# A change to a kernel

A Trainium2 kernel in raw Bass. Each change is traced through the code before it is run; then its result is given, and at the end why.

## The inputs

From the reference program:

~~~python
kernel_name = 'mk_flamingo_gated_d1_seqx_r2_8a8de3'
~~~

The reference program's inputs, by name, type and shape:

~~~text
x: float32 [8, 224, 2048]
ctx_1024: float32 [8, 750, 512]
mask_SxS2_ff0: float32 [224, 750]
g_xattn: float32 [1]
g_ffn: float32 [1]
L0_ffn_Wq: float32 [64, 2048]
L0_ffn_Wr: float32 [48, 64]
L0_ffn_aux_keys: float32 [512, 64]
L0_ffn_aux_values: float32 [512, 2048]
L0_ffn_Wvd: float32 [128, 2048]
L0_ffn_Wvu: float32 [2048, 128]
L0_ffn_Wu1: float32 [512, 2048]
L0_ffn_bu1: float32 [512]
L0_ffn_Wu2: float32 [1, 512]
L0_ffn_bu2: float32 [1]
L0_ffn_gate_w1: float32 []
L0_ffn_gate_bias: float32 []
L0_ffn_log_rel: float32 [512]
~~~

## The kernel

This version passes the check below. Parts that the changes do not touch are left out, as marked.

~~~python
from contextlib import ExitStack
import concourse.bass as bass
from concourse import mybir
ALU = mybir.AluOpType
ACT = mybir.ActivationFunctionType
AX = mybir.AxisListType
F32 = mybir.dt.float32
BF16 = mybir.dt.bfloat16
BATCH, SEQ, HID = 8, 224, 2048
CTX, CDIM = 750, 512
HEADS, KV = 32, 8
REP = HEADS // KV
D = HID // HEADS
GW = REP * D
TOP = 128
REST = SEQ - TOP
QUAD = TOP // REP
NB = REST // QUAD
NCH = 6
# ... lines 20 to 23 left out
GROUPS = BATCH * KV
PAIRS = GROUPS // 2
UNITS = REP + NB
# ... lines 27 to 29 left out
KC = HID // 128
# ... lines 31 to 34 left out
STAGE_SLOTS = 3
# ... lines 36 to 43 left out
RING = 3
def high(ap):
    return ap.bitcast(BF16)[..., 1::2]
# ... lines 47 to 50 left out
def evacs_before(n, on_dve):
    whole, part = divmod(n, UNITS)
    return sum(whole + (1 if m < part else 0) for m in range(UNITS) if evac_on_dve(m) == on_dve)
def flamingo_block(nc, x_top, x_rest, k_t, v_rows, mask, g_x, av_t, wvd_t, w1_t, wq_t, wr, wr_rows_in, keys_t, log_rel, b1, w2, wvu_t,
                   scalars, spill, out):
    with ExitStack() as ctx:
        def sb(name, shape, dt=F32):
            return ctx.enter_context(nc.sbuf_tensor(name, shape, dt))
        def pb(name, shape):
            return ctx.enter_context(nc.psum_tensor(name, shape, F32))
        def sem(name):
            return ctx.enter_context(nc.semaphore(name))
        ident = sb("ident", [128, 128])
        ones = sb("ones", [128, 128])
        tanh_gx = sb("tanh_gx", [128, 1])
        stats_top = sb("stats_top", [128, 4, 6])
# ... lines 67 to 72 stand in the diff
        ln_rstd = sb("ln_rstd", [128, 1 + NB])
        ln_eps = sb("ln_eps", [128, 1 + NB])
        ln_eighth = sb("ln_eighth", [128, 1 + NB])
        ln_minus = sb("ln_minus", [128, 1 + NB])
        ln_neg = sb("ln_neg", [128, 1 + NB])
        ln_scale = sb("ln_scale", [128, 1 + NB])
        ln_bias = sb("ln_bias", [128, 1 + NB])
        neg_max = sb("neg_max", [128, 4, 1])
        r_den = sb("r_den", [128, UNITS])
# ... lines 82 to 111 left out
        def carve(phase, shape, dt=F32):
# ... lines 113 to 116 left out
            at = used[phase]
# ... lines 118 to 128 left out
        xa = carve("keep", [128, BATCH, HID])
# ... lines 130 to 137 left out
        mask_sb = carve("attention", [128, 1 + NB, CTX])
# ... lines 139 to 142 left out
        xn_rest = carve("attention", [128, NB, KV * D])
        k_raw = carve("attention", [128, 2, CTX])
        k_lo = carve("attention", [128, 2, CTX], BF16)
# ... lines 146 to 148 left out
        q_t = carve("attention", [128, 2, 2, UNITS, 128], BF16)
        xb = carve("attention", [128, 3, NB, KV * D])
# ... lines 151 to 168 left out
        psum = pb("psum", [128, 8, 512])
        flat_ps = psum[:, :, :].rearrange("p b n -> p (b n)")
        mix_ps = psum[:, 6:8, :]
        def score_at(n):
            return 0 if n % 2 == 0 else 2 * 512 - MID
        def score_cols(n, main):
            if n % 2 == 0:
                return slice(0, MAIN) if main else slice(MAIN, CTX)
            return slice(MID, CTX) if main else slice(0, MID)
# ... lines 178 to 183 left out
        consts_set = sem("consts_set")
        ident_ready = sem("ident_ready")
        pads_zero = sem("pads_zero")
        v_ones_set = sem("v_ones_set")
# ... lines 188 to 193 stand in the diff
        rest_summed = sem("rest_summed")
        rest_gathered = sem("rest_gathered")
        rest_merged = sem("rest_merged")
        rest_spread = sem("rest_spread")
        top_merged = sem("top_merged")
        ln_ve_done = sem("ln_ve_done")
        ln_rstd_done = sem("ln_rstd_done")
        ln_scale_done = sem("ln_scale_done")
        ln_done = sem("ln_done")
        top_normed = sem("top_normed")
        rest_normed = sem("rest_normed")
        spilled = [sem(f"spilled{i}") for i in range(3)]
        k_loaded = [sem("k_loaded0"), sem("k_loaded1")]
        v_loaded = [sem("v_loaded0"), sem("v_loaded1")]
        k_split = sem("k_split")
        v_hi_done = sem("v_hi_done")
        v_split = sem("v_split")
        q_turned = sem("q_turned")
        q_hi_done = sem("q_hi_done")
        q_split = sem("q_split")
        scored = sem("scored")
# ... lines 215 to 281 left out
        def place(k):
            window, m = divmod(k, UNITS)
            return window, m
        def turned_slot(n):
            u, m = n // UNITS % 2, n % UNITS
            if m < REP:
                return m % 2, (0 if u == 0 else 5) + m // 2
# ... lines 289 to 294 stand in the diff
            else:
                eng.wait_ge(evac_a, evacs_before(n + 1, False))
        def rows_of(t):
            return xa[:, t, :] if t < BATCH else x2b[:, t - BATCH, :]
# ... lines 299 to 306 left out
        TAIL_BANKS = {(TILES - 2, 0): 7, (TILES - 2, 1): 0, (TILES - 2, 2): 1, (TILES - 2, 3): 3,
# ... lines 308 to 313 left out
        def _(sp):
            def load_rest(b):
                sp.dma_start(xb[:, b % 3], x_rest[b]).then_inc(rest_loaded[b % 3], 16)
            def load_top(b):
                sp.dma_start(xa[:, b, :], x_top[b]).then_inc(top_loaded[b], 16)
            def load_k(g):
                for part in range(2):
                    sp.dma_start(k_raw[D * part:D * part + D, g % 2, :], k_t[g]).then_inc(k_loaded[g % 2], 16)
            def load_v(g):
                sp.dma_start(v_raw[:, g % 2], v_rows[g].rearrange("p (c d) -> p c d", c=NCH)).then_inc(v_loaded[g % 2], 16)
            def gather_rest(b):
                sp.wait_ge(rest_summed, b + 1)
# ... lines 326 to 332 stand in the diff
                sp.wait_ge(x_added, KV * (b + 1))
                for r in range(REP):
                    for j in range(NB):
# ... lines 336 to 346 stand in the diff
            load_rest(1)
            for i in range(4):
                sp.dma_start(w1_raw[:, 4 * i:4 * i + 4, :], w1_t[i]).then_inc(w1_loaded[i], 16)
            sp.dma_start(wq_raw, wq_t).then_inc(weights_loaded, 16)
            for dst, src in ((wr_t[:, :], wr), (wr_rows[:, :], wr_rows_in), (scal, scalars), (keys_aug[0:BOT, :], keys_t)):
                sp.dma_start(dst[:], src).then_inc(small_loaded, 16)
            sp.wait_ge(pads_set, 1)
            sp.dma_start(keys_aug[BOT:BOT + 1, :], log_rel).then_inc(rel_loaded, 16)
            sp.dma_start(rk_aug[BOT:BOT + 1, :], log_rel).then_inc(rel_loaded, 16)
            for window in range(GROUPS):
                b, g = window // KV, window % KV
                if window + 2 < GROUPS:
                    sp.wait_ge(v_split, window + 1)
                    load_v(window + 2)
                    sp.wait_ge(scored, UNITS * (window + 1))
# ... lines 362 to 366 left out
                if g == 0 and b + 1 < BATCH and b > 0:
                    if b >= 2:
                        sp.wait_ge(spilled[(b + 1) % 3], 16 * REP * NB * ((b - 2) // 3 + 1))
# ... lines 370 to 374 left out
            def load_piece(i):
                slot = i % STAGE_SLOTS
                sp.dma_start(av_stage[:, slot], av_t[i]).then_inc(v2_loaded[slot], 16)
                sp.dma_start(wvd_stage[:, slot], wvd_t[i]).then_inc(v2_loaded[slot], 16)
            for b in (BATCH - 2, BATCH - 3):
                sp.wait_ge(spilled[b % 3], 16 * REP * NB * (b // 3 + 1))
            sp.dma_start(wvu, wvu_t).then_inc(wvu_loaded, 16)
            sp.wait_ge(scored, NU)
            sp.dma_start(b1_rows, b1).then_inc(rows_loaded, 16)
            sp.dma_start(w2_rows, w2).then_inc(rows_loaded, 16)
# ... lines 385 to 387 left out
            sp.wait_ge(spilled[(BATCH - 1) % 3], 16 * REP * NB * ((BATCH - 1) // 3 + 1))
            for i in range(STAGE_SLOTS, KC // 2):
                sp.wait_ge(v2_piece, i - STAGE_SLOTS + 1)
                load_piece(i)
                if i - STAGE_SLOTS in (0, 2, 4):
                    u = (i - STAGE_SLOTS) // 2
                    sp.dma_start(x2b[:, u, :], spill[128 * u:128 * u + 128]).then_inc(x2_loaded[u], 16)
            sp.wait_ge(v2_piece, KC // 2)
            for i in range(3, B_TILES):
                sp.dma_start(x2b[:, i, :], spill[128 * i:128 * i + 128]).then_inc(x2_loaded[i], 16)
            for u in ORDER[:-1]:
                sp.wait_ge(y_added, parts_before(u, 4))
                sp.dma_start(out[u], rows_of(u)).then_inc(out_stored, 16)
            u = ORDER[-1]
            for n in range(2):
                sp.wait_ge(y_added, parts_before(u, 2 * n + 2))
                sp.dma_start(out[u, :, 1024 * n:1024 * n + 1024], rows_of(u)[:, 1024 * n:1024 * n + 1024]).then_inc(out_stored, 16)
            sp.wait_ge(out_stored, 16 * (TILES + 1))
        @block.gpsimd
        def _(pool):
            pool.memset(ident[:, :], 0.0).then_inc(consts_set, 1)
            pool.wait_ge(consts_set, 1)
            pool.affine_select(out=ident[:, :], in_=ident[:, :], compare_op=ALU.not_equal, fill=1.0,
                               base=0, pattern=[[-1, 128]], channel_multiplier=1).then_inc(ident_ready, 1)
            pool.memset(ln_half[:, :], -0.5)
            pool.memset(ln_eps[:, :], EPS)
            pool.memset(ln_eighth[:, :], float(D) ** -0.5)
            pool.memset(ln_minus[:, :], -1.0)
            pool.memset(half_col[:, :], -0.5)
            pool.memset(eps_col[:, :], EPS)
            pool.memset(minus_one[:, :], -1.0)
# ... lines 419 to 440 stand in the diff
                ins.then_inc(small_step, 1)
                pool.wait_ge(small_step, steps[0])
            def root2(first, last):
                cols = slice(first, last)
# ... lines 445 to 452 stand in the diff
                if 0 <= n < NU:
                    evac_wait(pool, n)
# ... lines 455 to 475 stand in the diff
                    pool.tensor_tensor(w1_lo[:, i, :], w1_raw[:, i, :], high(w1_raw[:, i, :]), ALU.subtract).then_inc(w1_split, 1)
                if window == GROUPS - 2 and m == 4:
                    root2(0, EARLY)
                if m == 0 and 20 <= window < 22:
                    i = window - 20
                    pool.wait_ge(wq_hi_done, 1)
                    pool.tensor_tensor(wq_cat[:, 8 * i:8 * i + 8, BOT:2 * BOT], wq_raw[:, 8 * i:8 * i + 8, :], wq_cat[:, 8 * i:8 * i + 8, 0:BOT],
                                       ALU.subtract).then_inc(wq_split, 1)
# ... lines 484 to 486 left out
            small(pool.tensor_tensor(ga[:, :], rstd_all[:, :], rstd_all[:, :], ALU.mult))
            pool.tensor_tensor(log_var[:, :], ga[:, :], mv_all[:, :, 1], ALU.mult).then_inc(log_in_done, 1)
# ... lines 489 to 493 left out
            pool.tensor_tensor(base_bias[:, :], gb[:, :], minus_one[:, :], ALU.mult).then_inc(base_ready, 1)
# ... lines 495 to 497 left out
            pool.tensor_tensor(wvu_lo, wvu, high(wvu), ALU.subtract).then_inc(wvu_split, 1)
# ... lines 499 to 506 left out
            for tiles in GATES:
                cols = slice(tiles[0], tiles[-1] + 1)
                pool.wait_ge(dotted, tiles[-1] + 1)
                small(pool.tensor_scalar(ga[:, cols], learned[:, cols], scal[:, 3:4], -1.0, ALU.add, ALU.mult))
                sigmoid(cols)
                small(pool.tensor_scalar(gb[:, cols], ga[:, cols], 2.5 / (TAU_HIGH - TAU_LOW), None, ALU.mult))
                small(pool.tensor_tensor(ga[:, cols], gb[:, cols], norm_var[:, cols], ALU.add))
                small(pool.tensor_scalar(gb[:, cols], ga[:, cols], 0.0, 1.0, ALU.max, ALU.min))
                small(pool.tensor_scalar(ga[:, cols], gb[:, cols], scal_neg[:, 1:2], scal_neg[:, 2:3], ALU.mult, ALU.add))
                sigmoid(cols)
                small(pool.tensor_scalar(gb[:, cols], ga[:, cols], EARLY_EXIT, None, ALU.is_ge))
                small(pool.tensor_tensor(aux_scale[:, cols], ga[:, cols], gb[:, cols], ALU.mult))
                pool.wait_ge(weighed, tiles[-1] + 1)
                small(pool.tensor_tensor(gb[:, cols], wsum_all[:, cols], minus_one[:, cols], ALU.pow))
                small(pool.tensor_tensor(ga[:, cols], gb[:, cols], aux_scale[:, cols], ALU.mult))
                pool.tensor_scalar(aux_scale[:, cols], ga[:, cols], tanh_gf[:, 0:1], None, ALU.mult).then_inc(gate_ready, len(tiles))
# ... lines 523 to 550 stand in the diff
                if 0 <= n < NU and not evac_on_dve(n):
                    act.wait_ge(turned, n + 1)
                    act.activation(p_sb[:, n % RING, :], flat_ps[:, turned_at(n):turned_at(n) + CW], ACT.Copy).then_inc(evac_a, 1)
                n = k + 4
                if 0 <= n < NU:
                    act.wait_ge(maxed, n + 1)
                    act.activation(s_sb[:, n % RING, 0:CTX], s_sb[:, n % RING, 0:CTX], ACT.Exp, bias=neg_max[:, n % 4, :],
                                   scale=-1.0).then_inc(exped, 1)
                g = window + 1
                if m == 0 and 0 <= g < GROUPS:
                    act.wait_ge(v_loaded[g % 2], 16 * (g // 2 + 1))
                    if g >= 2:
                        act.wait_ge(valued, UNITS * (g - 1))
                    else:
# ... lines 565 to 576 stand in the diff
                if window == 2 and m == 2:
                    act.wait_ge(small_loaded, 64)
                    act.activation(tanh_gf[:, :], scal[:, 0:1], ACT.Tanh).then_inc(gf_tanh, 1)
                if window == 3 and m == 2:
                    act.wait_ge(weights_loaded, 16)
                    act.activation(wq_cat[:, :, 0:BOT], wq_raw, ACT.Copy).then_inc(wq_hi_done, 1)
                if window % KV == 5 and m in (4, 5, 6) and window >= 0 and later < BATCH:
                    norm_rest(later, m - 4)
                if k in (NU - 4, NU - 3):
                    round_h(0, k - (NU - 4))
            def base(u):
                act.wait_ge(base_ready, 1)
                act.activation(rows_of(u), rows_of(u), ACT.Identity, bias=base_bias[:, u:u + 1],
                               scale=base_scale[:, u:u + 1]).then_inc(base_done, 1)
            def query_lo(t):
# ... lines 592 to 594 left out
                act.activation(q_tmp, psum[BOT:2 * BOT, 3, 0:128], ACT.Copy).then_inc(q_half, 1)
# ... lines 596 to 598 left out
            def weigh(t):
                act.wait_ge(selected, t + 1)
                act.activation(w_rows, w_rows, ACT.Exp, bias=neg_top[:, :], accum_out=wsum_all[:, t:t + 1]).then_inc(weighed, 1)
            def copy_w(t):
                act.wait_ge(w_turned, t + 1)
                act.activation(w_t, psum[:, 6, :].rearrange("p (m n) -> p m n", m=4), ACT.Copy).then_inc(w_t_ready, 1)
            def round_z(t):
                act.wait_ge(z_summed, t + 1)
                act.activation(z_cat[:, t, 0, :], psum[:, 6, 0:128], ACT.Copy).then_inc(z_ready, 1)
# ... lines 608 to 611 left out
            act.wait_ge(spilled[(BATCH - 3) % 3], 16 * REP * NB * ((BATCH - 3) // 3 + 1))
            act.activation(g_rows[0:RDIM, :], psum[0:RDIM, 5, :], ACT.Copy, scale=float(RDIM) ** -0.5).then_inc(rk_ready, 1)
            act.activation(keys_aug[0:BOT, :], keys_aug[0:BOT, :], ACT.Copy, scale=float(BOT) ** -0.5).then_inc(tables_ready, 1)
            round_h(1, 1)
            act.wait_ge(route_summed, 1)
            act.activation(rk_aug[0:BOT, :], psum[0:BOT, 4, :], ACT.Copy).then_inc(tables_ready, 1)
            round_h(1, 2)
            query_lo(0)
            for t in range(1, TILES):
                if t + 1 <= TILES:
                    round_h(t, 3)
                if t == 1:
                    act.wait_ge(v2_piece, KC // 2)
                    act.activation(v2, psum[:, 6, :].rearrange("p (m n) -> p m n", m=4), ACT.Copy).then_inc(v2_ready, 1)
# ... lines 626 to 630 left out
                if t == LOG_STEP:
                    act.wait_ge(log_in_done, 1)
                    act.activation(log_var[:, :], log_var[:, :], ACT.Ln, bias=1.0).then_inc(log_var_done, 1)
# ... lines 634 to 636 left out
                if bases:
                    base(bases[0])
                if t + 1 < TILES:
                    round_h(t + 1, 1)
                if t == 1:
                    act.wait_ge(spilled[(BATCH - 1) % 3], 16 * REP * NB * ((BATCH - 1) // 3 + 1))
                round_z(t - 1)
                if len(bases) > 1:
                    base(bases[1])
                if t + 1 < TILES:
                    round_h(t + 1, 2)
                weigh(t)
            gelu(TILES - 1)
            copy_w(TILES - 1)
            round_z(TILES - 1)
# ... lines 652 to 665 stand in the diff
                    elif turn < 2 + NB:
# ... lines 667 to 673 stand in the diff
                pair = g // 2
                half, turn = turned_slot(n)
# ... lines 676 to 684 stand in the diff
                    cols = score_cols(n, True)
                    kk = high(k_raw[:, g % 2, cols]) if i == 0 else k_lo[:, g % 2, cols]
                    pe.matmul(flat_ps[:, score_at(n) + cols.start:score_at(n) + cols.stop], q_t[:, pair % 2, half, turn, :], kk,
                              start=(i == 0), stop=(i == 1))
            def score_mid(n):
                g = n // UNITS
                half, turn = turned_slot(n)
                if n >= 1:
                    pe.wait_ge(maxed, n)
                for i in range(2):
                    cols = score_cols(n, False)
                    kk = high(k_raw[:, g % 2, cols]) if i == 0 else k_lo[:, g % 2, cols]
                    mm = pe.matmul(flat_ps[:, score_at(n) + cols.start:score_at(n) + cols.stop], q_t[:, g // 2 % 2, half, turn, :], kk,
                                   start=(i == 0), stop=(i == 1))
                mm.then_inc(scored, 1)
            def turn_main(n):
# ... lines 701 to 705 left out
                for c in main_chunks(n):
                    at = turned_at(n) + c * 128
                    pe.transpose(flat_ps[:, at:at + 128], s_sb[:, n % RING, c * 128:(c + 1) * 128], ident[:, :])
            def turn_mid(n):
                if n >= 1:
                    evac_wait(pe, n - 1)
                for c in mid_chunks(n):
                    at = turned_at(n) + c * 128
                    mm = pe.transpose(flat_ps[:, at:at + 128], s_sb[:, n % RING, c * 128:(c + 1) * 128], ident[:, :])
                mm.then_inc(turned, 1)
            def value(n):
                g, m = n // UNITS, n % UNITS
                u = g % 2
                if m == 0:
# ... lines 720 to 726 stand in the diff
                for c in range(NCH):
                    rows = chunk_rows(c)
                    hi = high(p_sb[0:rows, n % RING, c * 128:(c + 1) * 128])
                    pe.matmul(o, hi, v_hi[0:rows, u, c, :], start=(c == 0), stop=False, skip_group_check=True)
                    pe.matmul(o[:, 0:D], hi, v_lo[0:rows, u, c, :], start=False, stop=False, skip_group_check=True)
                pe.wait_ge(p_split, n + 1)
                for c in range(NCH):
                    rows = chunk_rows(c)
                    lo = p_lo[0:rows, n % RING, c * 128:(c + 1) * 128]
                    mm = pe.matmul(o, lo, v_hi[0:rows, u, c, :], start=False, stop=(c == NCH - 1), skip_group_check=True)
                mm.then_inc(valued, 1)
            def turn_h(t, j):
# ... lines 739 to 743 left out
                for k in range(4):
                    mm = pe.transpose(psum[:, j % 2, k * 128:(k + 1) * 128], h_rows[:, j % 2, k * 128:(k + 1) * 128], ident[:, :])
                mm.then_inc(h_turned, 1)
            def sum_wide(t, j, halves=range(2)):
# ... lines 748 to 753 left out
                for kk in range(2 * halves[0], 2 * halves[-1] + 2):
                    k = 4 * j + kk
                    for n, (h, w) in enumerate(((h_hi, high(w1_raw[:, k, :])), (h_hi, w1_lo[:, k, :]), (h_lo, high(w1_raw[:, k, :])))):
                        mm = pe.matmul(psum[:, 2, :], h[:, j, kk, :], w, start=(k == 0 and n == 0), stop=(k == KC - 1 and n == 2))
                if 1 in halves:
                    mm.then_inc(w1_quarter, 1)
            def sum_query(t, j):
# ... lines 761 to 766 left out
                    pe.wait_ge(q_ready, t)
                for kk in range(4):
                    k = 4 * j + kk
                    for n, h in enumerate((h_hi, h_lo)):
# ... lines 771 to 776 stand in the diff
                    turn_main(k + 2)
                    turn_mid(k + 2)
                if 0 <= k + 5 < NU:
                    score_main(k + 5)
                if k >= 0:
                    value(k)
                if k in (NU - 4, NU - 3):
                    turn_h(0, k - (NU - 4))
                if k == NU - 2:
# ... lines 786 to 793 stand in the diff
                    for kk in range(2):
                        for m in range(4):
                            mm = pe.matmul(psum[:, 6, m * 128:(m + 1) * 128], av_stage[:, i % STAGE_SLOTS, kk, m * 128:(m + 1) * 128],
                                           wvd_stage[:, i % STAGE_SLOTS, kk, :], start=(i == 0 and kk == 0 and m == 0),
                                           stop=(i == KC // 2 - 1 and kk == 1), skip_group_check=True)
                    mm.then_inc(v2_piece, 1)
            def aux_part(t, i):
# ... lines 801 to 809 left out
                bank = TAIL_BANKS.get((u, n), 7)
# ... lines 811 to 821 left out
                cols = slice(512 * n, 512 * n + 512)
                for first, (z, w) in enumerate(((0, high(wvu[:, cols])), (0, wvu_lo[:, cols]), (1, high(wvu[:, cols])))):
                    mm = pe.matmul(aux_ps(u, n), z_cat[:, u, z, :], w, start=(first == 0), stop=(first == 2))
                mm.then_inc(aux_summed, 1)
            def turn_w(t):
# ... lines 827 to 831 left out
                for m in range(4):
                    mm = pe.transpose(psum[:, 6, m * 128:(m + 1) * 128], w_rows[:, m * 128:(m + 1) * 128], ident[:, :])
                mm.then_inc(w_turned, 1)
            def sum_z(t):
                pe.wait_ge(w_t_ready, t + 1)
                for m in range(4):
                    mm = pe.matmul(psum[:, 6, 0:128], v2[:, m, :], w_t[:, m, :], start=(m == 0), stop=(m == 3))
                mm.then_inc(z_summed, 1)
            def route(t):
# ... lines 841 to 847 left out
                pe.matmul(psum[:, 5, :], q_aug, keys_aug, start=True, stop=True).then_inc(routed, 1)
# ... lines 849 to 853 left out
            pe.matmul(psum[0:RDIM, 5, :], wr_t[:, :], keys_aug[0:BOT, :], start=True, stop=True).then_inc(rk_summed, 1)
# ... lines 855 to 858 left out
            pe.matmul(psum[0:BOT, 4, :], wr_rows[:, :], g_rows[0:RDIM, :], start=True, stop=True).then_inc(route_summed, 1)
            pe.wait_ge(x_added, GROUPS)
# ... lines 861 to 871 left out
            for t in range(1, TILES):
# ... lines 873 to 897 left out
                if t == LOG_STEP:
                    pe.wait_ge(log_summed, 1)
                    pe.matmul(psum[:, 7, 0:1], ones[:, :], log_sum[:, 0:1], start=True, stop=True).then_inc(mean_summed, 1)
# ... lines 901 to 914 left out
        @block.vector
        def _(dve):
            dve.memset(s_sb[:, :, CTX:CW], 0.0).then_inc(pads_zero, 1)
            dve.memset(v_hi[:, :, :, :], 1.0).then_inc(v_ones_set, 1)
# ... lines 919 to 925 stand in the diff
                    ins.then_inc(top_summed, 1)
            def rest_stats(b, j):
                if j == 0:
                    dve.wait_ge(rest_loaded[b % 3], 16 * (b // 3 + 1))
                ins = dve.bn_stats(stats_rest[:, j, :], xb[:, b % 3, j, :])
                if j == NB - 1:
                    ins.then_inc(rest_summed, 1)
            def merge_top(b):
# ... lines 934 to 949 stand in the diff
                b, slot = g // KV, g % KV
                o = mix_ps[:, g % 2, 0:UNITS * (D + 1)].rearrange("p (m e) -> p m e", m=UNITS)
                if units[0] == 0:
                    dve.wait_ge(valued, UNITS * (g + 1))
                    inverse = mix_ps[:, g % 2, 512 - UNITS:512]
                    dve.reciprocal(inverse, o[:, :, D]).then_inc(den_done, 1)
                    dve.wait_ge(den_done, 2 * g + 1)
                    dve.tensor_scalar(r_den[:, :], inverse, tanh_gx[:, 0:1], None, ALU.mult).then_inc(den_done, 1)
                    dve.wait_ge(den_done, 2 * g + 2)
                for m in units:
                    if m < REP:
                        xs = xa[:, b, slot * GW + m * D:slot * GW + m * D + D]
                    else:
                        xs = xb[:, b % 3, m - REP, slot * D:slot * D + D]
                    ins = dve.scalar_tensor_tensor(xs, o[:, m, 0:D], r_den[:, m:m + 1], xs, ALU.mult, ALU.add)
                if units[-1] == UNITS - 1:
                    ins.then_inc(x_added, 1)
# ... lines 967 to 974 left out
            def bank_stats(t, c):
                ins = dve.bn_stats(bn2[:, c, :], rows_of(t)[:, 512 * c:512 * c + 512])
                if c == 3:
                    ins.then_inc(bn2_done, 1)
            def merge2(t):
                dve.wait_ge(bn2_done, t + 1)
                dve.bn_aggr(mv_all[:, t, :], bn2[:, :, :]).then_inc(mv2_done, 1)
            def stage_h(t, j):
# ... lines 983 to 987 left out
                dve.tensor_scalar(h_rows[:, j % 2, :], rows[:, 512 * j:512 * j + 512], mv_all[:, t, 0:1], rstd_all[:, t:t + 1],
                                  ALU.subtract, ALU.mult).then_inc(h_staged, 1)
            STATS = {(0, 2): [0], (1, 2): [1], (2, 2): [2], (3, 2): [3], (1, 5): [4], (2, 5): [5], (3, 5): [6]}
            def split_h(t, j):
                dve.wait_ge(h_hi_done, 4 * t + j + 1)
                dve.tensor_tensor(h_lo[:, j], psum[:, j % 2, :].rearrange("p (k n) -> p k n", k=4), h_hi[:, j],
                                  ALU.subtract).then_inc(h_split, 1)
# ... lines 995 to 1000 stand in the diff
                                             mask_sb[:, max(n % UNITS - REP + 1, 0), :],
                                             -1.0, 3.4e38, ALU.add, ALU.min, neg_max[:, n % 4, :]).then_inc(maxed, 1)
                n = k + 2
                if 0 <= n < NU and evac_on_dve(n):
                    dve.wait_ge(turned, n + 1)
                    dve.tensor_copy(p_sb[:, n % RING, :], flat_ps[:, turned_at(n):turned_at(n) + CW]).then_inc(evac_v, 1)
                if m == 0 and window >= 1:
                    add_part(window - 1, range(0, 3))
# ... lines 1009 to 1022 stand in the diff
                        top_stats(b, i) if i < 4 else rest_stats(b, i - 4)
                    if window % KV == 4 and m == 2:
                        merge_top(b)
                        merge_rest(b)
                if (window % KV, m) in TOP_STATS2 and window >= KV:
                    c, u = TOP_STATS2[window % KV, m], window // KV - 1
                    if c == 0:
                        dve.wait_ge(x_added, KV * (u + 1))
# ... lines 1031 to 1041 left out
            dve.wait_ge(x_added, GROUPS)
            for b in range(BATCH - 3, BATCH - 1):
                dve.wait_ge(spilled[b % 3], 16 * REP * NB * (b // 3 + 1))
# ... lines 1045 to 1047 left out
            def dot(t):
                dve.wait_ge(gelu_done, t + 1)
                dve.tensor_tensor_reduce(g_rows, g_rows, w2_rows, 1.0, 0.0, ALU.mult, ALU.add, learned[:, t:t + 1]).then_inc(dotted, 1)
            def select(t):
# ... lines 1052 to 1061 left out
                dve.scalar_tensor_tensor(w_rows, w_rows, -1.0e30, psum[:, 5, :], ALU.mult, ALU.add).then_inc(logits_done, 1)
                dve.wait_ge(logits_done, t + 1)
                dve.tensor_reduce(neg_top[:, :], w_rows, AX.X, ALU.max, negate=True).then_inc(selected, 1)
            def preact(t):
# ... lines 1066 to 1070 left out
                dve.tensor_tensor(g_rows, psum[:, 2, :], b1_rows, ALU.add).then_inc(preact_done, 1)
            def join_query(t):
                dve.wait_ge(q_half, t + 1)
                dve.tensor_tensor(q_aug[0:BOT, :], psum[0:BOT, 3, 0:128], q_tmp, ALU.add).then_inc(q_ready, 1)
            def finish(t, i):
# ... lines 1076 to 1084 left out
                dve.scalar_tensor_tensor(rows, aux_ps(u, n), aux_scale[:, u:u + 1], rows, ALU.mult, ALU.add).then_inc(y_added, 1)
# ... lines 1086 to 1151 left out
def kernel(**inputs):
# ... lines 1153 to 1161 left out
    mask = _np.concatenate([mk[0:TOP].reshape(1, TOP, CTX),
# ... lines 1163 to 1197 left out
~~~

## The check

Each version is built for the chip and then run in the instruction-level simulator with its race detector on. The run must end, and the outputs must be finite and agree with the reference within bounds. A version can fail by a data race, a semaphore race, a deadlock, NaN or inf, wrong values, a read of memory that it has not written, or a refusal by the build. The simulator fills memory that was never written with NaN and refuses most reads of bytes that still belong to an earlier tile.

## Change 1, to the kernel above

~~~diff
--- before.py
+++ after.py
@@ -67,6 +67,11 @@
         stats_rest = sb("stats_rest", [128, NB, 6])
         gathered = sb("gathered", [QUAD, NB, REP, 6])
         mv_rest = sb("mv_rest", [QUAD, NB, 2])
+        quad = sb("quad", [128, 128])
+        own_mv = sb("own_mv", [128, NB, 2])
+        own_dev = sb("own_dev", [128, NB])
+        own_sq = sb("own_sq", [128, NB])
+        own_sum = sb("own_sum", [128, NB])
         ln_mv = sb("ln_mv", [128, 1 + NB, 2])
         ln_ve = sb("ln_ve", [128, 1 + NB])
         ln_half = sb("ln_half", [128, 1 + NB])
@@ -188,6 +193,15 @@
         gx_loaded = sem("gx_loaded")
         gx_tanh = sem("gx_tanh")
         mask_loaded = sem("mask_loaded")
+        mask_rest_loaded = sem("mask_rest_loaded")
+        first_top_loaded = [sem(f"first_top_loaded{c}") for c in range(4)]
+        quad_set = sem("quad_set")
+        own_merged = sem("own_merged")
+        own_averaged = sem("own_averaged")
+        own_step = sem("own_step")
+        own_spread = sem("own_spread")
+        rest_joined = sem("rest_joined")
+        rest_widened = sem("rest_widened")
         top_loaded = [sem(f"top_loaded{b}") for b in range(BATCH)]
         rest_loaded = [sem(f"rest_loaded{i}") for i in range(3)]
         top_summed = sem("top_summed")
@@ -289,6 +303,10 @@
             return u, 2 + (m - REP)
         def turn_range(window):
             return range(0, 4) if window % 2 == 0 else range(4, 7)
+        FIRST_TURNS = (range(0, 2), range(2, 5), range(5, 7))
+        FIRST_BANK = (1, 0, 1)
+        def queries_before(pair):
+            return 4 * pair + 2 if pair else 0
         def evac_wait(eng, n):
             if evac_on_dve(n):
                 eng.wait_ge(evac_v, evacs_before(n + 1, True))
@@ -326,7 +344,7 @@
                 for r in range(REP):
                     sp.dma_start(gathered[:, :, r, :], stats_rest[QUAD * r:QUAD * r + QUAD]).then_inc(rest_gathered, 16)
             def spread_rest(b):
-                sp.wait_ge(rest_merged, b + 1)
+                sp.wait_ge(rest_merged, b)
                 for r in range(REP):
                     sp.dma_start(ln_mv[QUAD * r:QUAD * r + QUAD, 1:1 + NB, :], mv_rest[:]).then_inc(rest_spread, 16)
             def spill_rest(b):
@@ -336,11 +354,13 @@
                         at = b * REST + j * QUAD
                         sp.dma_start(spill[at:at + QUAD].rearrange("i (g r d) -> i g r d", g=KV, r=REP)[:, :, r, :],
                                      xb[QUAD * r:QUAD * r + QUAD, b % 3, j].rearrange("i (g d) -> i g d", g=KV)).then_inc(spilled[b % 3], 16)
+            for c in range(4):
+                sp.dma_start(xa[:, 0, 512 * c:512 * c + 512], x_top[0, :, 512 * c:512 * c + 512]).then_inc(first_top_loaded[c], 16)
             load_rest(0)
             load_k(0)
+            sp.dma_start(mask_sb[:, 0:1, :], mask[:, 0:1, :]).then_inc(mask_loaded, 16)
             load_v(0)
-            gather_rest(0)
-            spread_rest(0)
+            sp.dma_start(mask_sb[:, 1:1 + NB, :], mask[:, 1:1 + NB, :]).then_inc(mask_rest_loaded, 16)
             load_k(1)
             load_v(1)
             load_top(1)
@@ -419,22 +439,39 @@
             pool.memset(euler[:, :], EULER)
             pool.memset(ones[:, :], 1.0).then_inc(consts_set, 1)
             pool.wait_ge(consts_set, 2)
-            def root(b):
-                pool.wait_ge(rest_spread, 16 * REP * (b + 1))
-                pool.wait_ge(top_merged, b + 1)
-                pool.tensor_tensor(ln_ve[:, :], ln_mv[:, :, 1], ln_eps[:, :], ALU.add).then_inc(ln_ve_done, 1)
-                pool.wait_ge(ln_ve_done, b + 1)
-                pool.tensor_tensor(ln_rstd[:, :], ln_ve[:, :], ln_half[:, :], ALU.pow).then_inc(ln_rstd_done, 1)
-            def factors(b):
-                pool.wait_ge(ln_rstd_done, b + 1)
-                if b > 0:
-                    pool.wait_ge(top_normed, 4 * b)
-                    pool.wait_ge(rest_normed, NB * b)
-                pool.tensor_tensor(ln_scale[:, :], ln_rstd[:, :], ln_eighth[:, :], ALU.mult).then_inc(ln_scale_done, 1)
-                pool.wait_ge(ln_scale_done, 2 * b + 1)
-                pool.tensor_tensor(ln_neg[:, :], ln_mv[:, :, 0], ln_scale[:, :], ALU.mult).then_inc(ln_scale_done, 1)
-                pool.wait_ge(ln_scale_done, 2 * b + 2)
-                pool.tensor_tensor(ln_bias[:, :], ln_neg[:, :], ln_minus[:, :], ALU.mult).then_inc(ln_done, 1)
+            pool.memset(quad[:, :], 0.0).then_inc(quad_set, 1)
+            for q in range(REP):
+                pool.wait_ge(quad_set, q + 1)
+                pool.affine_select(out=quad[:, :].rearrange("p (r i) -> p r i", r=REP), in_=quad[:, :].rearrange("p (r i) -> p r i", r=REP),
+                                   compare_op=ALU.not_equal, fill=1.0 / REP, base=-QUAD * q, pattern=[[0, REP], [-1, QUAD]],
+                                   channel_multiplier=1).then_inc(quad_set, 1)
+            def root(i, cols):
+                if i == 0:
+                    pool.wait_ge(top_merged, 1)
+                elif i == 1:
+                    pool.wait_ge(rest_joined, 1)
+                else:
+                    pool.wait_ge(rest_spread, 16 * REP * (i - 1))
+                    pool.wait_ge(top_merged, i)
+                pool.tensor_tensor(ln_ve[:, cols], ln_mv[:, cols, 1], ln_eps[:, cols], ALU.add).then_inc(ln_ve_done, 1)
+                pool.wait_ge(ln_ve_done, i + 1)
+                pool.tensor_tensor(ln_rstd[:, cols], ln_ve[:, cols], ln_half[:, cols], ALU.pow).then_inc(ln_rstd_done, 1)
+            def factors(i, cols):
+                pool.wait_ge(ln_rstd_done, i + 1)
+                if i >= 2:
+                    pool.wait_ge(top_normed, 4 * (i - 1))
+                    pool.wait_ge(rest_normed, NB * (i - 1))
+                pool.tensor_tensor(ln_scale[:, cols], ln_rstd[:, cols], ln_eighth[:, cols], ALU.mult).then_inc(ln_scale_done, 1)
+                pool.wait_ge(ln_scale_done, 2 * i + 1)
+                pool.tensor_tensor(ln_neg[:, cols], ln_mv[:, cols, 0], ln_scale[:, cols], ALU.mult).then_inc(ln_scale_done, 1)
+                pool.wait_ge(ln_scale_done, 2 * i + 2)
+                pool.tensor_tensor(ln_bias[:, cols], ln_neg[:, cols], ln_minus[:, cols], ALU.mult).then_inc(ln_done, 1)
+            def split_k(g):
+                pool.wait_ge(k_loaded[g % 2], 32 * (g // 2 + 1))
+                if g >= 2:
+                    pool.wait_ge(scored, UNITS * (g - 1))
+                pool.tensor_tensor(k_lo[:, g % 2, :], k_raw[:, g % 2, :], high(k_raw[:, g % 2, :]),
+                                   ALU.subtract).then_inc(k_split, 1)
             steps = [0]
             def small(ins):
                 steps[0] += 1
@@ -445,8 +482,17 @@
                 pool.wait_ge(mv2_done, last)
                 small(pool.tensor_tensor(ga[:, cols], mv_all[:, cols, 1], eps_col[:, cols], ALU.add))
                 pool.tensor_tensor(rstd_all[:, cols], ga[:, cols], half_col[:, cols], ALU.pow).then_inc(rstd2_done, last - first)
-            root(0)
-            factors(0)
+            whole = slice(0, 1 + NB)
+            top_col, rest_cols = slice(0, 1), slice(1, 1 + NB)
+            root(0, top_col)
+            factors(0, top_col)
+            split_k(0)
+            root(1, rest_cols)
+            factors(1, rest_cols)
+            pool.wait_ge(ln_done, 2)
+            for j in range(NB):
+                pool.tensor_scalar(xn_rest[:, j, 2 * D:], xb[:, 0, j, 2 * D:], ln_scale[:, 1 + j:2 + j], ln_bias[:, 1 + j:2 + j],
+                                   ALU.mult, ALU.add).then_inc(rest_widened, 1)
             for k in range(FIRST, NU):
                 window, m = place(k)
                 n = k + 2
@@ -455,21 +501,17 @@
                     pool.tensor_tensor(p_lo[:, n % RING, :], p_sb[:, n % RING, :], high(p_sb[:, n % RING, :]),
                                        ALU.subtract).then_inc(p_split, 1)
                 g = window + 2
-                if m == 5 and 0 <= g < GROUPS:
-                    pool.wait_ge(k_loaded[g % 2], 32 * (g // 2 + 1))
-                    if g >= 2:
-                        pool.wait_ge(scored, UNITS * (g - 1))
-                    pool.tensor_tensor(k_lo[:, g % 2, :], k_raw[:, g % 2, :], high(k_raw[:, g % 2, :]),
-                                       ALU.subtract).then_inc(k_split, 1)
+                if m == 5 and 1 <= g < GROUPS:
+                    split_k(g)
                 g = window + 1
                 if m == 2 and 0 <= g < GROUPS:
                     pool.wait_ge(v_hi_done, g + 1)
                     pool.tensor_tensor(v_lo[:, g % 2], v_raw[:, g % 2], v_hi[:, g % 2, :, 0:D],
                                        ALU.subtract).then_inc(v_split, 1)
                 if m == 0 and window >= 0 and window % KV == 5 and window // KV + 1 < BATCH:
-                    root(window // KV + 1)
+                    root(window // KV + 2, whole)
                 if m == 1 and window >= 0 and window % KV == 5 and window // KV + 1 < BATCH:
-                    factors(window // KV + 1)
+                    factors(window // KV + 2, whole)
                 if m == 0 and 4 <= window < 4 + KC:
                     i = window - 4
                     pool.wait_ge(w1_loaded[i // 4], 16)
@@ -523,28 +565,34 @@
                 pool.wait_ge(gate_ready, tiles[-1] + 1)
         @block.scalar
         def _(act):
-            act.dma_start(xa[:, 0, :], x_top[0]).then_inc(top_loaded[0], 16)
             act.dma_start(tanh_gx[:, :], g_x).then_inc(gx_loaded, 16)
-            act.dma_start(mask_sb[:, :, :], mask).then_inc(mask_loaded, 16)
             act.wait_ge(gx_loaded, 16)
             act.activation(tanh_gx[:, :], tanh_gx[:, :], ACT.Tanh).then_inc(gx_tanh, 1)
             def norm_top(pair):
                 b, at = pair // 4, pair % 4 * 2 * GW
-                act.wait_ge(ln_done, b + 1)
+                act.wait_ge(ln_done, b + 2 if b else 1)
                 act.activation(xn_top[:, :], xa[:, b, at:at + 2 * GW], ACT.Identity, bias=ln_bias[:, 0:1],
                                scale=ln_scale[:, 0:1]).then_inc(top_normed, 1)
             def norm_rest(b, j):
-                act.wait_ge(ln_done, b + 1)
-                act.activation(xn_rest[:, j, :], xb[:, b % 3, j, :], ACT.Identity, bias=ln_bias[:, 1 + j:2 + j],
+                act.wait_ge(ln_done, b + 2)
+                cols = slice(0, KV * D if b else 2 * D)
+                act.activation(xn_rest[:, j, cols], xb[:, b % 3, j, cols], ACT.Identity, bias=ln_bias[:, 1 + j:2 + j],
                                scale=ln_scale[:, 1 + j:2 + j]).then_inc(rest_normed, 1)
             def round_h(t, j):
                 act.wait_ge(h_turned, 4 * t + j + 1)
                 if t >= 1:
                     act.wait_ge(w1_quarter, 4 * (t - 1) + j + 1)
                 act.activation(h_hi[:, j], psum[:, j % 2, :].rearrange("p (k n) -> p k n", k=4), ACT.Copy).then_inc(h_hi_done, 1)
+            def round_q(bank, pair, half, turns, count):
+                act.wait_ge(q_turned, count)
+                act.activation(q_t[D * half:D * half + D, pair % 2, half, turns[0]:turns[-1] + 1, :],
+                               mix_ps[D * half:D * half + D, bank, 0:128 * len(turns)].rearrange("p (t n) -> p t n", n=128),
+                               ACT.Copy).then_inc(q_hi_done, 1)
+            def round_first(i):
+                for half in range(2):
+                    round_q(FIRST_BANK[i], 0, half, FIRST_TURNS[i], i + 1)
             norm_top(0)
-            for j in range(NB):
-                norm_rest(0, j)
+            round_first(0)
             for k in range(FIRST, NU):
                 window, m = place(k)
                 n = k + 2
@@ -565,12 +613,13 @@
                         act.wait_ge(v_ones_set, 1)
                     act.activation(v_hi[:, g % 2, :, 0:D], v_raw[:, g % 2], ACT.Copy).then_inc(v_hi_done, 1)
                 pair = window // 2 + 1
-                if m in (3, 4) and 0 <= pair < PAIRS:
-                    half, turns = m - 3, turn_range(window)
-                    act.wait_ge(q_turned, window + 3)
-                    act.activation(q_t[D * half:D * half + D, pair % 2, half, turns[0]:turns[-1] + 1, :],
-                                   mix_ps[D * half:D * half + D, (window + 1) % 2, 0:128 * len(turns)].rearrange("p (t n) -> p t n", n=128),
-                                   ACT.Copy).then_inc(q_hi_done, 1)
+                if m in (3, 4) and 1 <= pair < PAIRS:
+                    round_q((window + 1) % 2, pair, m - 3, turn_range(window), window + 4)
+                if k == -4:
+                    for j in range(NB):
+                        norm_rest(0, j)
+                if k in (-3, -2):
+                    round_first(k + 4)
                 if m == 6 and window % 2 == 1 and pair + 1 < PAIRS:
                     norm_top(pair + 1)
                 later = (window - 5) // KV + 1
@@ -652,14 +701,25 @@
         @block.tensor
         def _(pe):
             pe.wait_ge(ident_ready, 1)
+            def turn_first(i):
+                pe.wait_ge(top_normed, 1)
+                if i == 1:
+                    pe.wait_ge(rest_normed, NB)
+                if i == 2:
+                    pe.wait_ge(q_split, 2)
+                turn_rows(0, FIRST_TURNS[i], FIRST_BANK[i])
             def turn_q(window):
-                pair, g = window // 2 + 1, 2 * (window // 2 + 1)
-                at = pair % 4 * 2 * D
+                pair = window // 2 + 1
                 pe.wait_ge(top_normed, pair + 1)
                 pe.wait_ge(rest_normed, NB * (pair // 4 + 1))
+                if window == 0:
+                    pe.wait_ge(rest_widened, NB)
+                    pe.wait_ge(q_split, 6)
                 if window >= 1:
                     pe.wait_ge(x_added, window)
-                turns = turn_range(window)
+                turn_rows(pair, turn_range(window), (window + 1) % 2)
+            def turn_rows(pair, turns, bank):
+                at = pair % 4 * 2 * D
                 for i, turn in enumerate(turns):
                     if turn < 2:
                         src = xn_top[:, turn * 128:turn * 128 + 128]
@@ -667,7 +727,7 @@
                         src = xn_rest[:, turn - 2, at:at + 2 * D]
                     else:
                         src = xn_top[:, GW + (turn - 5) * 128:GW + (turn - 5) * 128 + 128]
-                    mm = pe.transpose(mix_ps[:, (window + 1) % 2, i * 128:(i + 1) * 128], src, ident[:, :])
+                    mm = pe.transpose(mix_ps[:, bank, i * 128:(i + 1) * 128], src, ident[:, :])
                 mm.then_inc(q_turned, 1)
             def score_main(n):
                 g, m = n // UNITS, n % UNITS
@@ -676,9 +736,13 @@
                 if m == 0:
                     pe.wait_ge(k_split, g + 1)
                 if g % 2 == 0 and m in (0, 1):
-                    pe.wait_ge(q_split, 4 * pair + m + 1)
-                if (g % 2, m) in ((0, UNITS - 1), (1, 1)):
-                    pe.wait_ge(q_split, 4 * pair + 3 + half)
+                    pe.wait_ge(q_split, queries_before(pair) + m + 1)
+                if pair == 0 and (g, m) == (0, REP):
+                    pe.wait_ge(q_split, 3)
+                if pair == 0 and g == 1 and m in (0, 1):
+                    pe.wait_ge(q_split, 5 + m)
+                if pair > 0 and (g % 2, m) in ((0, UNITS - 1), (1, 1)):
+                    pe.wait_ge(q_split, queries_before(pair) + 3 + half)
                 if n >= 2:
                     pe.wait_ge(maxed, n - 1)
                 for i in range(2):
@@ -720,7 +784,7 @@
                     pe.wait_ge(v_split, g + 1)
                     if g >= 2:
                         pe.wait_ge(x_added, g - 1)
-                    pe.wait_ge(q_split, min(2 * g + 4, 4 * PAIRS))
+                    pe.wait_ge(q_split, min(2 * g + 6, 4 * PAIRS + 2) if g else 4)
                 evac_wait(pe, n)
                 at = m * (D + 1)
                 o = mix_ps[:, g % 2, at:at + D + 1]
@@ -771,6 +835,12 @@
                         mm = pe.matmul(psum[:, 3, 0:128], wq_cat[:, k, :], h[:, j, kk, :], start=(k == 0 and n == 0),
                                        stop=(k == KC - 1 and n == 1))
                 mm.then_inc(query_quarter, 1)
+            turn_first(0)
+            pe.wait_ge(quad_set, 1 + REP)
+            pe.wait_ge(own_merged, 1)
+            pe.matmul(psum[:, 5, 0:NB], quad[:, :], own_mv[:, :, 0], start=True, stop=True).then_inc(own_averaged, 1)
+            pe.wait_ge(own_step, 3)
+            pe.matmul(psum[:, 3, 0:NB], quad[:, :], own_sum[:, :], start=True, stop=True).then_inc(own_spread, 1)
             for k in range(FIRST, NU):
                 window, m = place(k)
                 if 0 <= k + 2 < NU:
@@ -786,8 +856,10 @@
                     sum_wide(0, 0)
                 if 0 <= k + 5 < NU:
                     score_mid(k + 5)
-                if m == 2 and 0 <= window // 2 + 1 < PAIRS:
+                if m == 2 and 1 <= window // 2 + 1 < PAIRS:
                     turn_q(window)
+                if k in (-3, -2):
+                    turn_first(k + 4)
             def sum_v2(pieces):
                 for i in pieces:
                     pe.wait_ge(v2_loaded[i % STAGE_SLOTS], 32 * (1 + i // STAGE_SLOTS))
@@ -919,7 +991,9 @@
             dve.memset(keys_aug[BOT:128, :], 0.0)
             dve.memset(rk_aug[:, :], 0.0).then_inc(pads_set, 1)
             def top_stats(b, c):
-                if c == 0:
+                if b == 0:
+                    dve.wait_ge(first_top_loaded[c], 16)
+                elif c == 0:
                     dve.wait_ge(top_loaded[b], 16)
                 ins = dve.bn_stats(stats_top[:, c, :], xa[:, b, 512 * c:512 * c + 512])
                 if c == 3:
@@ -934,16 +1008,38 @@
                 dve.wait_ge(top_summed, b + 1)
                 dve.bn_aggr(ln_mv[:, 0, :], stats_top[:, :, :]).then_inc(top_merged, 1)
             def merge_rest(b):
-                dve.wait_ge(rest_gathered, 16 * REP * (b + 1))
+                dve.wait_ge(rest_gathered, 16 * REP * b)
                 for j in range(NB):
                     ins = dve.bn_aggr(mv_rest[:, j, :], gathered[:, j, :, :])
                 ins.then_inc(rest_merged, 1)
-            for j in range(NB):
-                rest_stats(0, j)
+            def split_q(bank, pair, half, turns, count):
+                dve.wait_ge(q_hi_done, count)
+                dve.tensor_tensor(q_t[D - D * half:2 * D - D * half, pair % 2, half, turns[0]:turns[-1] + 1, :],
+                                  mix_ps[D * half:D * half + D, bank, 0:128 * len(turns)].rearrange("p (t n) -> p t n", n=128),
+                                  q_t[D * half:D * half + D, pair % 2, half, turns[0]:turns[-1] + 1, :],
+                                  ALU.subtract).then_inc(q_split, 1)
+            def split_first(i):
+                for half in range(2):
+                    split_q(FIRST_BANK[i], 0, half, FIRST_TURNS[i], 2 * i + half + 1)
             for c in range(4):
                 top_stats(0, c)
             merge_top(0)
-            merge_rest(0)
+            for j in range(NB):
+                rest_stats(0, j)
+            dve.wait_ge(rest_summed, 1)
+            for j in range(NB):
+                ins = dve.bn_aggr(own_mv[:, j, :], stats_rest[:, j, :])
+            ins.then_inc(own_merged, 1)
+            dve.wait_ge(own_averaged, 1)
+            dve.tensor_tensor(own_dev[:, :], own_mv[:, :, 0], psum[:, 5, 0:NB], ALU.subtract).then_inc(own_step, 1)
+            dve.wait_ge(own_step, 1)
+            dve.tensor_tensor(own_sq[:, :], own_dev[:, :], own_dev[:, :], ALU.mult).then_inc(own_step, 1)
+            dve.wait_ge(own_step, 2)
+            dve.tensor_tensor(own_sum[:, :], own_sq[:, :], own_mv[:, :, 1], ALU.add).then_inc(own_step, 1)
+            dve.tensor_copy(ln_mv[:, 1:1 + NB, 0], psum[:, 5, 0:NB])
+            split_first(0)
+            dve.wait_ge(own_spread, 1)
+            dve.tensor_copy(ln_mv[:, 1:1 + NB, 1], psum[:, 3, 0:NB]).then_inc(rest_joined, 1)
             dve.wait_ge(mask_loaded, 16)
             dve.wait_ge(gx_tanh, 1)
             def add_part(g, units):
@@ -995,6 +1091,8 @@
             for k in range(FIRST, NU + TO_CLOSE):
                 window, m = place(k)
                 n = k + 4
+                if n == REP:
+                    dve.wait_ge(mask_rest_loaded, 16)
                 if 0 <= n < NU:
                     dve.wait_ge(scored, n + 1)
                     dve.tensor_tensor_reduce(s_sb[:, n % RING, 0:CTX], flat_ps[:, score_at(n):score_at(n) + CTX],
@@ -1009,14 +1107,10 @@
                 if m == 1 and window >= 1:
                     add_part(window - 1, range(3, UNITS))
                 pair = window // 2 + 1
-                if m in (4, 5) and 0 <= pair < PAIRS:
-                    half, turns = m - 4, turn_range(window)
-                    dve.wait_ge(q_hi_done, 2 * (window + 2) + half + 1)
-                    ins = dve.tensor_tensor(q_t[D - D * half:2 * D - D * half, pair % 2, half, turns[0]:turns[-1] + 1, :],
-                                      mix_ps[D * half:D * half + D, (window + 1) % 2, 0:128 * len(turns)].rearrange("p (t n) -> p t n", n=128),
-                                      q_t[D * half:D * half + D, pair % 2, half, turns[0]:turns[-1] + 1, :],
-                                      ALU.subtract)
-                    ins.then_inc(q_split, 1)
+                if m in (4, 5) and 1 <= pair < PAIRS:
+                    split_q((window + 1) % 2, pair, m - 4, turn_range(window), 2 * (window + 3) + m - 4 + 1)
+                if k in (-2, -1):
+                    split_first(k + 3)
                 b = window // KV + 1
                 if 0 <= window < GROUPS and b < BATCH:
                     for i in STATS.get((window % KV, m), ()):
~~~

### Trace

1. Hunks in diff order.
- SBUF: adds `quad` [128,128] and `own_mv`, `own_dev`, `own_sq`, `own_sum`.
- Semaphores: twelve new ones (`first_top_loaded` counts four).
- Helpers: `FIRST_TURNS`, `FIRST_BANK`, `queries_before`.
- SP: `spread_rest` waits `b`; batch 0 top in four column pieces; mask split in two; `gather_rest(0)` and `spread_rest(0)` gone.
- Pool: builds `quad`; `root`/`factors` take a step index and columns; `split_k(0)` moves ahead of the loop; Pool fills `xn_rest` columns 128 and up for batch 0.
- Act: `ln_done` counts change; `round_q`, `round_first`; `norm_rest(0, j)` moves to k = -4.
- PE: `turn_first`, `turn_rows`, new `q_split` counts, two matmuls into PSUM banks 5 and 3.
- DVE: new prologue; `split_q`, `split_first`; `mask_rest_loaded` at n = 4.

2. Sizes: BATCH 8, KV 8, GROUPS 64, PAIRS 32, REP 4, NB 3, UNITS 7, D 64. The new SBUF is 512 + 24 + 3·12 = 572 bytes per partition; the arena lines are left out, so no total can be formed. FIRST is left out, but the old loop turned pair 0 in windows -2 and -1 at m = 2, so FIRST is at most -12 and k = -7, -5, -4, -3, -2 all run.

3. Is `quad` the right matrix? The select value is p - 32q - i, which is zero at p = 32q + i, for every r. Four selects put 1/4 at each p ≡ i mod 32. `quad_set` goes 1 from the memset, then 2 to 5; the waits 1 to 4 and PE's `1 + REP` = 5 match. Then `quad.T @ own_mv[:, :, 0]` is the mean over the four partitions that share a row. The second matmul averages dev² + var, which is the row variance for equal counts of 512. The values are right.

4. Does every operand of that chain have a writer and an order? `own_mv` is complete at `own_merged` 1. DVE waits `own_averaged`, then `own_step` 1 and 2; PE waits 3. DVE reads one PSUM operand at a time, and its SBUF operands all start at partition 0. `bn_aggr` gets a two-dimensional [128,6] input where `merge_top` gives three dimensions; it is the same stream of two triplets per partition, and the Trainium skill does not say anything against it. `own_mv[:, :, 0]` steps only in the free dimension. This closes, with that form as a small doubt.

5. Can DVE and PE collide in banks 5 and 3? DVE reads bank 5 while PE may write bank 3, which are different banks; the Trainium skill's PSUM page counts collisions by bank and quadrant. DVE reads bank 3 after `own_spread`. A later transpose into the evacuation area, wherever `turned_at` (left out) puts it, needs `exped` of n = 0, hence `maxed` 1, which DVE issues after those copies and which follows them in its strict FIFO queue. Early scores need `k_split`, `q_split` 1 and lie in the score area; `score_at` starts at 0 or 1024 - MID and spans 750 columns, so it ends by column 1536 if MID is at least 238, as the bank cut at 512 needs. Closed by the waits on `maxed`.

6. Does the prologue deadlock?
- DVE: top stats, `merge_top(0)` gives `top_merged` 1.
- Pool: `root(0)`, `factors(0)` give `ln_done` 1.
- Act: `norm_top(0)` gives `top_normed` 1.
- PE: `turn_first(0)` gives `q_turned` 1.
- Act: `round_first(0)` gives `q_hi_done` 1 and 2.
- DVE meanwhile reaches `own_merged`; PE answers after `turn_first(0)`. DVE then runs `split_first(0)`, waits `own_spread`, and raises `rest_joined`.
- Pool, after `split_k(0)` (its `k_loaded` 32 comes from two unblocked loads), runs `root(1)` and `factors(1)`.

No arrow points backward, so this closes.

7. Loop start, by k.
- -7: Act `v_hi` needs `v_loaded[0]` only.
- -5: PE scores n = 0; Pool splits V.
- -4: DVE `maxed` 1; Act exp 0, then three `norm_rest(0, j)` on `ln_done` 2.
- -3: PE scores n = 2, whose mid part needs `maxed` 2; DVE supplies it at its k = -3 from `scored` 2. Then `turn_first(1)` on `rest_normed` 3. Act exp 1 and `round_first(1)` on `q_turned` 2.
- -2: PE turns n = 0, scores n = 3 with `maxed` 3, and runs `turn_first(2)`. DVE runs n = 2, then `split_first(1)` on `q_hi_done` 3 and 4. Act runs `round_first(2)` on `q_turned` 3.
- -1: PE scores n = 4, waiting `q_split` 3, which DVE raised at -2. DVE runs `split_first(2)`.
- 0: DVE waits `mask_rest_loaded` for n = 4, the first unit whose mask index is above 0.

No cycle is found.

8. Do the counts hold later?
- `q_turned`: 3 before window 0, then `window + 4`.
- `q_hi_done`: 6, then 2w + 7 and 2w + 8; DVE waits `2 * (window + 3) + m - 4 + 1`, the same.
- `q_split`: 6 before pair 1, then 4 per pair, so 4·pair + 2.
- Pair 0: group 0 units 0 to 3 use turns 0 and 1 (waits 1, 2); m = 4 uses half 0 of turn 2 (wait 3); group 1 uses 5 and 6, and its rest units need 4, already passed.
- A middle pair, 5: 25 and 26 for turns 0 to 3 from 22 + 2; (0,6) waits 25, and (1,1) waits 26. Is 25 right for turn 4? `queries_before(5)` is 22, so m = 0 waits 23, m = 1 waits 24, then 25 and 26: the figures just given for m = 0 and 1 were off, and the corrected ones match the production order.
- The last value group waits min(132, 130) = 130 = 6 + 4·31.

9. Are the mix banks free when rewritten? `FIRST_BANK` is 1, 0, 1. `turn_first(2)` waits `q_split` 2, after both readers of bank 1. `turn_q(0)` rewrites bank 1 with `q_split` 6. `value(0)` writes bank 0 after `q_split` 4. `turn_q(1)` writes bank 0 after `x_added` 1. Act and DVE may read one bank together only on different halves, partitions 0-63 and 64-127, because each split waits for its own half's `q_hi_done`. This closes.

10. Is all of `xn_rest` written before it is read? Act writes columns 0-127 for pair 0; Pool writes 128-511. `turn_first(1)` reads 0-127 after `rest_normed` 3; `turn_q(0)` starts at column 128 after `rest_widened` 3. Pool reads `xb[:, 0, j]` after `rest_joined`, behind DVE's `rest_loaded` wait. `add_part` first writes columns at 128 for group 2, long after `turn_q(0)`. `norm_top(1)` at k = -1 overwrites `xn_top` after Act has waited `q_turned` 3, so `turn_first(2)` has read it.

11. Do batches 1 to 7 still count right? For b = 1: `gather_rest(1)` waits `rest_summed` 2, `merge_rest(1)` waits 64, `spread_rest(1)` waits `rest_merged` 1, `root(2)` waits `rest_spread` 64 and `top_merged` 2, `factors(2)` waits `top_normed` 4, `rest_normed` 3. `ln_done` reaches 3 and `norm_top(4)` waits 3. At b = 7 the step is 8, with `rest_spread` 448 of seven spreads. Column 0 and columns 1-3 of `ln_scale` and `ln_bias` are disjoint while Act reads the first and Pool writes the rest.

12. `top_loaded[0]` gets no increment now; the printed wait uses it only for b ≥ 1, and Act's read of `xa` follows `ln_done`. Each new semaphore has increments from one producer, and the DMA ones are single transfers.

13. No fault was found. The riskiest new access is batch 0's `xn_rest` shared by Act and Pool, closed by `pe.wait_ge(rest_widened, NB)`. Remaining doubts are the arena size and the two-dimensional `bn_aggr` input. The forecast is that the version passes.

Verdict before the run: it passes the check (chance of passing: 85 in 100).

### Result

The version passed the check. It also gave the right result on a Trainium2 chip.

## Why change 1 passed

A near version failed with a semaphore race:

~~~text
SemaphoreRace: PE (I-4938) waits for semaphore $140 rest_normed >= 3, which can be met by Pool (I-703) (incremented it to 1), Pool (I-704) (incremented it to 2), Pool (I-705) (incremented it to 3) and also by Activation (I-2459) (incremented it to 4), Activation (I-2461) (incremented it to 5), Activation (I-2463) (incremented it to 6): on hardware the wait may pass after either.
~~~

From that version to this one:

~~~diff
--- before.py
+++ after.py
@@ -202,4 +202,5 @@
         own_spread = sem("own_spread")
         rest_joined = sem("rest_joined")
+        rest_widened = sem("rest_widened")
         top_loaded = [sem(f"top_loaded{b}") for b in range(BATCH)]
         rest_loaded = [sem(f"rest_loaded{i}") for i in range(3)]
@@ -460,5 +461,5 @@
                 if i >= 2:
                     pool.wait_ge(top_normed, 4 * (i - 1))
-                    pool.wait_ge(rest_normed, NB * i)
+                    pool.wait_ge(rest_normed, NB * (i - 1))
                 pool.tensor_tensor(ln_scale[:, cols], ln_rstd[:, cols], ln_eighth[:, cols], ALU.mult).then_inc(ln_scale_done, 1)
                 pool.wait_ge(ln_scale_done, 2 * i + 1)
@@ -492,5 +493,5 @@
             for j in range(NB):
                 pool.tensor_scalar(xn_rest[:, j, 2 * D:], xb[:, 0, j, 2 * D:], ln_scale[:, 1 + j:2 + j], ln_bias[:, 1 + j:2 + j],
-                                   ALU.mult, ALU.add).then_inc(rest_normed, 1)
+                                   ALU.mult, ALU.add).then_inc(rest_widened, 1)
             for k in range(FIRST, NU):
                 window, m = place(k)
@@ -711,6 +712,7 @@
                 pair = window // 2 + 1
                 pe.wait_ge(top_normed, pair + 1)
-                pe.wait_ge(rest_normed, NB * (pair // 4 + 2))
+                pe.wait_ge(rest_normed, NB * (pair // 4 + 1))
                 if window == 0:
+                    pe.wait_ge(rest_widened, NB)
                     pe.wait_ge(q_split, 6)
                 if window >= 1:
~~~

The riskiest place is batch 0's `xn_rest`, now filled by two engines. Act's `norm_rest(0, j)` writes columns 0 to 127, and Pool's `pool.tensor_scalar(xn_rest[:, j, 2 * D:], ...)` writes the rest. PE needs to know of each separately: `turn_first(1)` reads Act's part after `pe.wait_ge(rest_normed, NB)`, and `turn_q(0)` starts at column 128 and reads Pool's part after `pe.wait_ge(rest_widened, NB)`.

The near version let Pool's three instructions raise `rest_normed` too. Its message names that pair: PE's wait for 3 can be met by Pool's three increments or by Activation's. No line orders Act's three against Pool's three, since both follow `ln_done` 2. Three Pool increments could therefore release a PE wait that stands for Act's columns; the wait is likely the one in `turn_first(1)`. The rule, from the message: a threshold that either engine's increments can reach, with nothing ordering the other's after them or after the wait, says nothing about which of them finished.

In this version `rest_normed` is raised by Act alone, so 3 means Act's three. The counts follow: Pool's wait drops to `NB * (i - 1)` and PE's to `NB * (pair // 4 + 1)`.

The trace in hindsight. The forecast was right. Steps 10 and 12 decided it: separate column ranges, separate semaphores, one producer each.

Step 8 is false at "25 and 26 for turns 0 to 3 from 22 + 2", which it then mends itself. `queries_before(5)` is 4·5 + 2 = 22, so the waits for turns 0 to 3 are 23 and 24, as its correction says; 25 and 26 belong to turns 4 to 6.

Step 7 is false where it says that at k = -7 Act's `v_hi` "needs `v_loaded[0]` only": for g below 2 the code also has `act.wait_ge(v_ones_set, 1)`. DVE raises that semaphore with a memset at its start, so no cycle follows.

Step 6's claim that no arrow points backward holds on recount, and so do its counts. Steps 2 and 5 rested on left-out lines (the arena, `MID`, `turned_at`). The pass settles for the build and simulator the space and the two-dimensional `bn_aggr` input, and the given chip result shows right output.

To carry over. When a change splits the filling of one buffer between two engines, check that each engine raises its own semaphore, or that the increments a wait does not count are ordered after the wait or after those it counts, and that every count on the old semaphore still means the increments its wait needs.
